# A change to a kernel

A Trainium2 kernel in Tile. Each change is traced through the code before it is run; then its result is given, and at the end why.

## The inputs

The reference program's inputs, by name, type and shape:

~~~text
x: float32 [4, 1024, 512]
ctx_768: float32 [4, 1024, 384]
L0_xattn_Wq: float32 [512, 1024]
L0_xattn_Wk: float32 [384, 1024]
L0_xattn_Wv: float32 [384, 1024]
L0_xattn_Wo: float32 [1024, 512]
L0_xattn_bo: float32 [512]
L0_xattn_gamma: float32 [512]
L0_xattn_beta: float32 [512]
L1_xattn_norm_w: float32 [512]
L1_xattn_wq: float32 [512, 512]
L1_xattn_wkv: float32 [384, 1024]
L1_xattn_wout: float32 [512, 512]
~~~

## The kernel

This version passes the check below. Lines that stand in the diff are not repeated here, as marked.

~~~python
from collections import deque
from contextlib import ExitStack
import numpy as np
import concourse.bass as bass
import concourse.tile as tile
from concourse import mybir
from concourse._compat import with_exitstack
from concourse.masks import make_identity
F32 = mybir.dt.float32
AF = mybir.ActivationFunctionType
ALU = mybir.AluOpType
AX = mybir.AxisListType
P = 128
S = 1024
NT = S // P
DQ = 512
NQ = DQ // P
DC = 384
NC_ = DC // P
H = 16
HD0 = 64
INNER = H * HD0
NPAIR = INNER // P
HD1 = 32
NGRP = DQ // P
FH = DQ // 2
EPS = 1e-5
EPS_L2 = 1e-12
class Units:
# ... lines 30 to 35 stand in the diff
        return sum(c for c, _ in self.todo)
# ... lines 37 to 51 stand in the diff
    x, c = a["x"], a["ctx_768"]
# ... lines 53 to 66 stand in the diff
        if turn[0]:
            nc.scalar.copy(dst, src)
        else:
# ... lines 70 to 75 stand in the diff
    for i, n in enumerate(("gamma", "beta", "norm_w")):
        nc.scalar.dma_start(cols[:, i, :], a[n])
    bo = const.tile([P, DQ], F32, name="bo")
    nc.scalar.dma_start(bo, a["bo"].partition_broadcast(P))
    cos = const.tile([P, NT, HD1], F32, name="cos")
    nc.scalar.dma_start(cos, a["cos"])
    sin = const.tile([P, NT, HD1], F32, name="sin")
    nc.scalar.dma_start(sin, a["sin"])
    def rsqrt(o, v):
        nc.gpsimd.tensor_tensor(o, v, nhalf[:, : v.shape[1]], ALU.pow)
    def context_units(b, ct):
        raws = {}
        def load(h):
            for t in range(4 * h, 4 * h + 4):
                raws[t] = sb.tile([P, DC], F32, tag="row", bufs=5, name=f"c_{b}_{t}")
                nc.sync.dma_start(raws[t], c[b, t * P : (t + 1) * P, :])
        def turn_over(h, k):
            if k == 0:
                ct.append(sb.tile([P, NC_, 512], F32, tag="ctxT", bufs=2, name=f"cT_{b}_{h}"))
            pp = bank(f"ptc_{b}_{h}_{k}")
            for t in range(4):
                nc.tensor.transpose(pp[:, t * P : (t + 1) * P], raws[4 * h + t][:, k * P : (k + 1) * P], ident)
            evac(ct[h][:, k, :], pp)
        res = []
        for h in range(2):
            res.append((0.0, lambda h=h: load(h)))
            res += [(0.45, lambda h=h, k=k: turn_over(h, k)) for k in range(NC_)]
        return res
    def norm_units(b, layer, hT, rows):
        got = {}
        def stats(h):
            src = rows(h)
            rs = sb.tile([P, 4], F32, tag="rs", bufs=2, name=f"rs{layer}_{b}_{h}")
            xn = []
            if layer == 0:
                mv = sb.tile([P, 4, 2], F32, tag="mv", bufs=2, name=f"mv_{b}_{h}")
                for t in range(4):
                    st = sb.tile([P, 6], F32, tag="st", bufs=2, name=f"st_{b}_{h}_{t}")
                    nc.vector.bn_stats(st, src[t])
                    nc.vector.bn_aggr(mv[:, t, :], st)
                ve = sb.tile([P, 4], F32, tag="ve", bufs=2, name=f"ve_{b}_{h}")
                nc.gpsimd.tensor_scalar(ve, mv[:, :, 1], 1.0, EPS, ALU.mult, ALU.add)
                rsqrt(rs, ve)
                for t in range(4):
                    nc.vector.tensor_scalar(
                        src[t], src[t], mv[:, t, 0:1], rs[:, t : t + 1], ALU.subtract, ALU.mult
                    )
                xn = src
            else:
                ss = sb.tile([P, 4], F32, tag="ve", bufs=2, name=f"ss_{b}_{h}")
                for t in range(4):
                    xn.append(sb.tile([P, DQ], F32, tag="row", bufs=5, name=f"xn_{b}_{h}_{t}"))
                    nc.scalar.activation(xn[t], src[t], AF.Square, accum_out=ss[:, t : t + 1])
                ms = sb.tile([P, 4], F32, tag="ms", bufs=2, name=f"ms_{b}_{h}")
                nc.gpsimd.tensor_scalar(ms, ss, 1.0 / DQ, EPS, ALU.mult, ALU.add)
                rsqrt(rs, ms)
                for t in range(4):
                    nc.vector.tensor_scalar_mul(xn[t], src[t], rs[:, t : t + 1])
            got[h] = xn
        def turn_over(h, k):
            if k == 0:
                hT.append(sb.tile([P, NQ, 512], F32, tag="hT", bufs=2, name=f"hT{layer}_{b}_{h}"))
            pp = bank(f"pth{layer}_{b}_{h}_{k}")
            for t in range(4):
                nc.tensor.transpose(pp[:, t * P : (t + 1) * P], got[h][t][:, k * P : (k + 1) * P], ident)
            if layer == 0:
                nc.scalar.activation(
                    hT[h][:, k, :], pp, AF.Identity, bias=cols[:, 1, k : k + 1], scale=cols[:, 0, k : k + 1]
                )
            else:
                nc.vector.tensor_scalar_mul(hT[h][:, k, :], pp, cols[:, 2, k : k + 1])
        return [
            [(0.0, lambda h=h: stats(h))] + [(0.45, lambda h=h, k=k: turn_over(h, k)) for k in range(NQ)]
            for h in range(2)
        ]
    def load_rows(b):
        def rows(h):
            res = []
            for t in range(4 * h, 4 * h + 4):
                r = sb.tile([P, DQ], F32, tag="row", bufs=5, name=f"xr_{b}_{t}")
                nc.sync.dma_start(r, x[b, t * P : (t + 1) * P, :])
                res.append(r)
            return res
        return rows
    def load_x(b, xt):
        for t in range(NT):
            xt.append(sb.tile([P, DQ], F32, tag="x", bufs=8, name=f"x_{b}_{t}"))
            nc.sync.dma_start(xt[t], x[b, t * P : (t + 1) * P, :])
            nc.gpsimd.tensor_add(xt[t], xt[t], bo)
    def add_units(xt, lhs, w, name, cs, then=None):
        n = len(cs)
        def one(t, i, pp=[None]):
            if i == 0:
                pp[0] = bank(f"{name}_{t}")
            nc.tensor.matmul(
                pp[0], lhs(cs[i])[:, t * P : (t + 1) * P], w(cs[i]), start=i == 0, stop=i == n - 1
            )
            if i == n - 1:
                nc.vector.tensor_add(xt[t], xt[t], pp[0])
                if then is not None:
                    then(t)
        return [[(0.86, lambda t=t, i=i: one(t, i)) for i in range(n)] for t in range(NT)]
    def pair_load(b, p):
        w = sb.tile([P, NQ + 2 * NC_, P], F32, tag="wpair", bufs=2, name=f"w_{b}_{p}")
        f = slice(p * P, (p + 1) * P)
        nc.sync.dma_start(w[:, :NQ, :], a["Wq"][:, f].rearrange("(n p) m -> p n m", p=P))
        nc.sync.dma_start(w[:, NQ : NQ + NC_, :], a["Wk"][:, f].rearrange("(n p) m -> p n m", p=P))
        nc.sync.dma_start(w[:, NQ + NC_ :, :], a["Wv"][:, f].rearrange("(n p) m -> p n m", p=P))
        return w
    def pair_units(b, p, w, hT, ct, res):
# ... lines 186 to 207 stand in the diff
            if t == 3:
                evac(res["v"][:, 4 * h : 4 * h + 4, :].rearrange("p t f -> p (t f)"), st["pp"])
        return (
            [(0.86, lambda h=h, k=k: project("kT", ct, NQ, NC_, h, k)) for h in range(2) for k in range(NC_)]
            + [(0.86, lambda h=h, k=k: project("qT", hT, 0, NQ, h, k)) for h in range(2) for k in range(NQ)]
            + [(0.66, lambda h=h, t=t: values(h, t)) for h in range(2) for t in range(4)]
        )
    BQ = 2
    r = [slice(j * HD0, (j + 1) * HD0) for j in range(2)]
    class Attention0:
        def __init__(self, b, units):
            self.b, self.u = b, units
            self.turned = None
            self.blocks = deque()
# ... lines 222 to 228 stand in the diff
                        sc[j][:, kb * 512 : (kb + 1) * 512],
                        pr["qT"][r[j], i * P : (i + 1) * P],
                        pr["kT"][r[j], kb * 512 : (kb + 1) * 512],
                        start=True,
                        stop=True,
                    )
            return sc
        def step(self, p, i, pr, us):
            n = f"{self.b}_{p}_{i}"
            sc = self.scores(p, i, pr)
            m = sb.tile([P, 2], F32, tag="m", bufs=3, name=f"m_{n}")
            l = sb.tile([P, 2], F32, tag="l", bufs=3, name=f"l_{n}")
            li = sb.tile([P, 2], F32, tag="li", bufs=3, name=f"li_{n}")
            e = [sb.tile([P, S], F32, tag="e", bufs=4, name=f"e0_{n}_{j}") for j in range(2)]
            def top(j):
                nc.vector.tensor_reduce(m[:, j : j + 1], sc[j], AX.X, ALU.max, negate=True)
# ... lines 245 to 266 stand in the diff
                HD0**-0.5,
                0.0,
                ALU.mult,
# ... lines 270 to 300 stand in the diff
                if i % BQ == BQ - 1:
                    self.blocks.append((p, i // BQ, pr))
                self.turned = None
        def product(self):
            p, q, pr = self.blocks.popleft()
# ... lines 306 to 333 stand in the diff
        f0, f1 = half * FH, (half + 1) * FH
        wk = sb.tile([P, NC_, 2, FH], F32, tag="wkv", bufs=1, name=f"wkv_{half}")
        for i in range(2):
            nc.sync.dma_start(
                wk[:, :, i, :], a["wkv"][:, i * DQ + f0 : i * DQ + f1].rearrange("(n p) m -> p n m", p=P)
            )
# ... lines 340 to 346 stand in the diff
            return ap.rearrange("p (t h d) -> p t h d", t=TH, d=HD1)
        def spread(ap):
            return ap.unsqueeze(2).to_broadcast([P, TH, FH // HD1, ap.shape[2]])
        def project(t0, i):
            if i == 0:
                tiles[t0] = [bank(f"{name}_p{t0}")]
            pp = tiles[t0][0]
            t = t0 + i
            for k in range(nk):
                nc.tensor.matmul(
                    pp[:, i * FH : (i + 1) * FH],
                    src[t // 4][:, k, (t % 4) * P : (t % 4 + 1) * P],
                    w(k),
                    start=k == 0,
                    stop=k == nk - 1,
# ... lines 362 to 425 stand in the diff
                    st["pp"][:, i * FH : (i + 1) * FH],
                    ct[t // 4][:, k, (t % 4) * P : (t % 4 + 1) * P],
                    wk[:, k, 1, :],
                    start=k == 0,
# ... lines 430 to 507 stand in the diff
        return w
    def flat(lists):
# ... lines 510 to 544 stand in the diff
            elif p % 2 == 0:
                if p == 2:
                    load_x(b, xt)
                i = p // 2 - 1
                wo[i] = wo_load(a["Wo"], i, f"wo0_{b}_{i}")
                outs = add_units(
                    xt,
                    lambda n: pairs[n]["vals"],
                    lambda n, i=i: wo[i][:, n % 2, :],
                    f"po0_{b}_{i}",
                    (p - 2, p - 1),
                )
# ... lines 557 to 621 stand in the diff
    work.add(tail)
    work.drain()
def _rope_tables():
    inv_freq = 1.0 / 10000.0 ** (np.arange(0, HD1, 2, dtype=np.float32) / HD1)
    freqs = np.einsum("i,j->ij", np.arange(S, dtype=np.float32), inv_freq)
    emb = np.concatenate([freqs, freqs], axis=-1)
    cos, sin = np.cos(emb).astype(np.float32), np.sin(emb).astype(np.float32)
    sin[:, : HD1 // 2] *= -1
    return [np.ascontiguousarray(v.reshape(NT, P, HD1).transpose(1, 0, 2)) for v in (cos, sin)]
def kernel(**inputs):
    import concourse.bacc as bacc
    from concourse.bass_utils import run_bass_kernel_spmd as run
    def by_feature(v):
        return np.ascontiguousarray(np.asarray(v).reshape(NQ, P).T)
    L0, L1 = "L0_xattn_", "L1_xattn_"
    given = {n: np.ascontiguousarray(inputs[n]) for n in ("x", "ctx_768")}
    given |= {n: np.ascontiguousarray(inputs[L0 + n]) for n in ("Wq", "Wk", "Wv", "Wo", "bo")}
    given |= {n: by_feature(inputs[L0 + n]) for n in ("gamma", "beta")}
    given |= {n: np.ascontiguousarray(inputs[L1 + n]) for n in ("wq", "wkv", "wout")}
    given["norm_w"] = by_feature(inputs[L1 + "norm_w"])
    given["cos"], given["sin"] = _rope_tables()
    nc = bacc.Bacc("TRN2", target_bir_lowering=False, num_devices=1)
    arrays = {f"in_{n}_dram": v for n, v in given.items()}
    aps = {n: nc.dram_tensor(f"in_{n}_dram", v.shape, F32, kind="ExternalInput").ap() for n, v in given.items()}
    out = nc.dram_tensor("out_0_dram", given["x"].shape, F32, kind="ExternalOutput").ap()
    with tile.TileContext(nc) as tc:
        xattn_kernel(tc, aps, out)
    r = run(nc, [arrays], core_ids=[0])
    return r.results[0]["out_0_dram"]
~~~

## The check

Each version is built for the chip and then run in the instruction-level simulator with its race detector on. The run must end, and the outputs must be finite and agree with the reference within bounds. A version can fail by a data race, a semaphore race, a deadlock, NaN or inf, wrong values, a read of memory that it has not written, or a refusal by the build. The simulator fills memory that was never written with NaN and refuses most reads of bytes that still belong to an earlier tile. Tile gives a tile its slot at its first write; tiles of one tag take their slots in the order in which the code first writes them, while other ready work may be reordered; a deadlock over slots is found when the kernel is built.

## Change 1, to the kernel above

~~~diff
--- before.py
+++ after.py
@@ -30,6 +30,7 @@
     def __init__(self):
         self.todo = deque()
         self.owed = 0.0
+        self.done = 0
     def add(self, units):
         self.todo.extend(units)
     def total(self):
@@ -37,15 +38,32 @@
     def fill(self, us):
         self.owed += us
         while self.todo and self.owed > 0:
-            c, f = self.todo.popleft()
-            f()
-            self.owed -= c
+            self.owed -= self.one()
         if not self.todo:
             self.owed = min(self.owed, 0.0)
+    def one(self):
+        c, f = self.todo.popleft()
+        f()
+        self.done += 1
+        return c
+    def end(self):
+        return self.done + len(self.todo)
+    def until(self, end):
+        while self.done < end:
+            self.owed -= self.one()
     def drain(self):
-        while self.todo:
-            self.todo.popleft()[1]()
+        self.until(self.end())
         self.owed = 0.0
+def weave(chains, lag):
+    res = []
+    for i in range(len(chains) + lag):
+        if i < len(chains):
+            res += chains[i][0]
+        if 0 < i <= len(chains):
+            res += chains[i - 1][1]
+        if i >= lag:
+            res += chains[i - lag][2]
+    return res
 @with_exitstack
 def xattn_kernel(ctx: ExitStack, tc: tile.TileContext, a: dict, out: bass.AP):
     nc = tc.nc
@@ -53,14 +71,15 @@
     B = x.shape[0]
     const = ctx.enter_context(tc.tile_pool(name="const", bufs=1))
     sb = ctx.enter_context(tc.tile_pool(name="sb", bufs=2))
-    ps_s = ctx.enter_context(tc.tile_pool(name="ps_s", bufs=2, space=bass.MemoryType.PSUM))
-    ps_t = ctx.enter_context(tc.tile_pool(name="ps_t", bufs=2, space=bass.MemoryType.PSUM))
-    ps_f = ctx.enter_context(tc.tile_pool(name="ps_f", bufs=2, space=bass.MemoryType.PSUM))
+    ps_s = ctx.enter_context(tc.tile_pool(name="ps_s", bufs=3, space=bass.MemoryType.PSUM))
+    ps_f = ctx.enter_context(tc.tile_pool(name="ps_f", bufs=1, space=bass.MemoryType.PSUM))
     ctx.enter_context(tc.manual_schedule())
+    def score(name, shape=(P, S)):
+        return ps_s.tile(list(shape), F32, tag="s", name=name)
+    which = {"n": 0, "one": False}
     def bank(name):
-        return ps_f.tile([P, 512], F32, tag="f", name=name)
-    def tbank(name):
-        return ps_t.tile([P, 512], F32, tag="t", name=name)
+        which["n"] = 1 if which["one"] else which["n"] ^ 1
+        return ps_f.tile([P, 512], F32, tag=f"f{which['n']}", name=name)
     turn = [0]
     def evac(dst, src):
         turn[0] ^= 1
@@ -70,6 +89,8 @@
             nc.vector.tensor_copy(dst, src)
     ident = const.tile([P, P], F32, name="ident")
     make_identity(nc, ident)
+    ones = const.tile([P, HD1], F32, name="ones")
+    nc.gpsimd.memset(ones, 1.0)
     nhalf = const.tile([P, 16], F32, name="nhalf")
     nc.gpsimd.memset(nhalf, -0.5)
     cols = const.tile([P, 3, NQ], F32, name="cols")
@@ -186,22 +207,22 @@
         n = f"{b}_{p}"
         def project(what, src, w0, nk, h, k, st={}):
             if h == 0 and k == 0:
-                res[what] = sb.tile([P, S], F32, tag="qk", bufs=6, name=f"{what}0_{n}")
+                res[what] = sb.tile([P, S], F32, tag="qk", bufs=8, name=f"{what}0_{n}")
             if k == 0:
                 st["pp"] = bank(f"p{what}0_{n}_{h}")
-            nc.tensor.matmul(st["pp"], w[:, w0 + k, :], src[h][:, k, :], start=k == 0, stop=k == nk - 1)
+            nc.tensor.matmul(st["pp"], w()[:, w0 + k, :], src[h][:, k, :], start=k == 0, stop=k == nk - 1)
             if k == nk - 1:
                 evac(res[what][:, h * 512 : (h + 1) * 512], st["pp"])
         def values(h, t, st={}):
             if h == 0 and t == 0:
-                res["v"] = sb.tile([P, NT, P], F32, tag="v", bufs=2, name=f"v0_{n}")
+                res["v"] = sb.tile([P, NT, P], F32, tag="v", bufs=3, name=f"v0_{n}")
             if t == 0:
                 st["pp"] = bank(f"pv0_{n}_{h}")
             for k in range(NC_):
                 nc.tensor.matmul(
                     st["pp"][:, t * P : (t + 1) * P],
                     ct[h][:, k, t * P : (t + 1) * P],
-                    w[:, NQ + NC_ + k, :],
+                    w()[:, NQ + NC_ + k, :],
                     start=k == 0,
                     stop=k == NC_ - 1,
                 )
@@ -222,7 +243,7 @@
             self.e, self.rb, self.eT = {}, {}, {}
         def scores(self, p, i, pr):
             n = f"{self.b}_{p}_{i}"
-            sc = [ps_s.tile([P, S], F32, tag="s", name=f"s0_{n}_{j}") for j in range(2)]
+            sc = [score(f"s0_{n}_{j}") for j in range(2)]
             for kb in range(2):
                 for j in range(2):
                     nc.tensor.matmul(
@@ -245,22 +266,21 @@
             def exp(j):
                 nc.scalar.activation(e[j], sc[j], AF.Exp, bias=m[:, j : j + 1], accum_out=l[:, j : j + 1])
             top(0)
-            self.turn_over(0, 0)
-            self.turn_over(0, 1)
+            self.turn_over(0)
             exp(0)
             top(1)
-            self.u.fill(us * 0.4)
-            self.turn_over(1, 0)
+            self.turned_evac(0)
+            self.u.fill(us * 0.5)
             exp(1)
-            self.u.fill(us * 0.4)
-            self.turn_over(1, 1)
+            self.turn_over(1)
+            self.turned_evac(1)
             whole = bool(self.blocks)
             self.turned_over()
-            self.u.fill(us * 0.2)
+            self.u.fill(us * 0.5)
             if whole:
                 self.product()
             nc.vector.reciprocal(li, l)
-            rb = sb.tile([P, P], F32, tag="rb", bufs=4, name=f"rb_{n}")
+            rb = sb.tile([P, P], F32, tag="rb", bufs=3, name=f"rb_{n}")
             nc.gpsimd.tensor_scalar(
                 rb.rearrange("p (j d) -> p j d", j=2),
                 li.unsqueeze(2).to_broadcast([P, 2, HD0]),
@@ -270,31 +290,29 @@
                 ALU.add,
             )
             self.turned = (p, i, pr, e, rb)
-        def turn_over(self, j, g):
+        def turn_over(self, j):
             if self.turned is None:
                 return
             p, i, pr, e, rb = self.turned
             key = (p, i // BQ)
-            if (j, g) == (0, 0) and i % BQ == 0:
+            if j == 0 and i % BQ == 0:
                 self.eT[key] = [
                     sb.tile([P, NT, BQ * P], F32, tag="big", bufs=4, name=f"eT_{self.b}_{p}_{i}_{jj}")
                     for jj in range(2)
                 ]
                 self.rb[key] = []
-            if (j, g) == (0, 0):
+            if j == 0:
                 self.rb[key].append(rb)
-            pp = tbank(f"pe_{self.b}_{p}_{i}_{j}_{g}")
-            for k in range(4):
-                nc.tensor.transpose(
-                    pp[:, k * P : (k + 1) * P], e[j][:, (4 * g + k) * P : (4 * g + k + 1) * P], ident
-                )
-            i0 = i % BQ
-            to = self.eT[key][j][:, 4 * g : 4 * g + 4, i0 * P : (i0 + 1) * P]
-            of = pp.rearrange("p (k q) -> p k q", q=P)
-            if g == 0:
-                nc.scalar.copy(to, of)
-            else:
-                nc.vector.tensor_copy(to, of)
+            pp = score(f"pe_{self.b}_{p}_{i}_{j}", (P, NT, P))
+            for k in range(NT):
+                nc.tensor.transpose(pp[:, k, :], e[j][:, k * P : (k + 1) * P], ident)
+            to = self.eT[key][j][:, :, i % BQ * P : (i % BQ + 1) * P]
+            self.pp = (to, pp)
+            nc.scalar.copy(to[:, :4], pp[:, :4])
+        def turned_evac(self, j):
+            if self.turned is not None:
+                to, pp = self.pp
+                nc.vector.tensor_copy(to[:, 4:], pp[:, 4:])
         def turned_over(self):
             if self.turned is not None:
                 p, i, pr, _, _ = self.turned
@@ -306,28 +324,27 @@
             n = f"{self.b}_{p}_{q}"
             eT = self.eT.pop((p, q))
             W = BQ * P
-            rT = tbank(f"rT_{n}")
+            av = bank(f"av_{n}")
             for k, rb in enumerate(self.rb.pop((p, q))):
-                nc.tensor.transpose(rT[:, k * P : (k + 1) * P], rb, ident)
-            rs = sb.tile([P, W], F32, tag="rTs", bufs=2, name=f"rTs_{n}")
-            nc.scalar.copy(rs, rT[:, :W])
-            av = bank(f"av_{n}")
+                nc.tensor.transpose(av[:, W + k * P : W + (k + 1) * P], rb, ident)
             for k in range(NT):
                 for j in range(2):
                     nc.tensor.matmul(
                         av[r[j], :W], pr["v"][:, k, r[j]], eT[j][:, k, :], start=k == 0, stop=k == NT - 1
                     )
             if q == 0:
-                pr["vals"] = sb.tile([P, S], F32, tag="vals", bufs=6, name=f"vals0_{self.b}_{p}")
-            nc.vector.tensor_mul(pr["vals"][:, q * W : (q + 1) * W], av[:, :W], rs)
-        def finish(self):
+                pr["vals"] = sb.tile([P, S], F32, tag="vals", bufs=5, name=f"vals0_{self.b}_{p}")
+            o = pr["vals"][:, q * W : (q + 1) * W]
+            nc.scalar.copy(o, av[:, W:])
+            nc.vector.tensor_mul(o, av[:, :W], o)
+        def finish(self, us):
             for j in range(2):
-                for g in range(2):
-                    self.turn_over(j, g)
-                    self.u.fill(0.9)
+                self.turn_over(j)
+                self.turned_evac(j)
+                self.u.fill(us * 0.25)
             self.turned_over()
             while self.blocks:
-                self.u.fill(1.8)
+                self.u.fill(us * 0.25)
                 self.product()
     TH = 2
     def half_load(half):
@@ -340,7 +357,7 @@
         wq = sb.tile([P, NQ, FH], F32, tag="wpair", bufs=2, name=f"wq1_{half}")
         nc.sync.dma_start(wq, a["wq"][:, f0:f1].rearrange("(n p) m -> p n m", p=P))
         return wk, wq
-    def rotated_units(dst, src, nk, w, name):
+    def rotated_chains(dst, src, nk, w, name):
         hd, nh = HD1 // 2, TH * FH // HD1
         tiles = {}
         def heads(ap):
@@ -362,64 +379,51 @@
                 )
             if i < TH - 1:
                 return
+            sq = sb.tile([P, TH * FH], F32, tag="sq", bufs=1, name=f"{name}_q{t0}")
+            nc.scalar.activation(sq, pp, AF.Square)
             c_, s_ = cos[:, t0 : t0 + TH, :], sin[:, t0 : t0 + TH, :]
-            t1 = sb.tile([P, TH * FH], F32, tag="t1", bufs=2, name=f"{name}_a{t0}")
-            t2 = sb.tile([P, TH * FH], F32, tag="t2", bufs=2, name=f"{name}_b{t0}")
+            t1 = sb.tile([P, TH * FH], F32, tag="t1", bufs=3, name=f"{name}_a{t0}")
+            t2 = sb.tile([P, TH * FH], F32, tag="t2", bufs=1, name=f"{name}_b{t0}")
             nc.vector.tensor_mul(heads(t1), heads(pp), spread(c_))
             nc.vector.tensor_mul(heads(t2)[:, :, :, :hd], heads(pp)[:, :, :, hd:], spread(s_[:, :, :hd]))
             nc.vector.tensor_mul(heads(t2)[:, :, :, hd:], heads(pp)[:, :, :, :hd], spread(s_[:, :, hd:]))
             nc.gpsimd.tensor_add(t1, t1, t2)
-            nc.gpsimd.tensor_mul(t2, t1, t1)
-            tiles[t0] = [t1, t2]
-        def lengths(t0):
-            t1, t2 = tiles[t0]
             ss = sb.tile([P, nh], F32, tag="ss", bufs=2, name=f"{name}_s{t0}")
-            nc.vector.tensor_reduce(ss, t2.rearrange("p (h d) -> p h d", d=HD1), AX.X, ALU.add)
+            nc.vector.tensor_reduce(ss, sq.rearrange("p (h d) -> p h d", d=HD1), AX.X, ALU.add)
             sm = sb.tile([P, nh], F32, tag="sm", bufs=2, name=f"{name}_m{t0}")
             nc.gpsimd.tensor_scalar_max(sm, ss, EPS_L2 * EPS_L2)
             ri = sb.tile([P, nh], F32, tag="ri", bufs=2, name=f"{name}_r{t0}")
             rsqrt(ri, sm)
-            nc.gpsimd.tensor_mul(
-                t2.rearrange("p (h d) -> p h d", d=HD1),
-                t1.rearrange("p (h d) -> p h d", d=HD1),
-                ri.unsqueeze(2).to_broadcast([P, nh, HD1]),
-            )
+            t1h = t1.rearrange("p (h d) -> p h d", d=HD1)
+            nc.gpsimd.tensor_mul(t1h, t1h, ri.unsqueeze(2).to_broadcast([P, nh, HD1]))
+            tiles[t0] = t1
         def turn_over(t0):
-            if t0 == 0:
-                dst.extend(sb.tile([P, S], F32, tag="qk", bufs=6, name=f"{name}_{g}") for g in range(2))
-            t2 = tiles.pop(t0)[1]
+            t1 = tiles.pop(t0)
             pt = bank(f"{name}_t{t0}")
             for g in range(2):
                 for i in range(TH):
                     nc.tensor.transpose(
                         pt[:, (g * TH + i) * P : (g * TH + i + 1) * P],
-                        t2[:, i * FH + g * P : i * FH + (g + 1) * P],
+                        t1[:, i * FH + g * P : i * FH + (g + 1) * P],
                         ident,
                     )
             nc.scalar.copy(dst[0][:, t0 * P : (t0 + TH) * P], pt[:, : TH * P])
             nc.vector.tensor_copy(dst[1][:, t0 * P : (t0 + TH) * P], pt[:, TH * P :])
         cost = 0.44 * nk
-        res = []
-        for t0 in range(0, NT + TH, TH):
-            if t0 < NT:
-                res.append((cost, lambda t0=t0: project(t0, 0)))
-            if t0 > 0:
-                res.append((0.0, lambda t0=t0: lengths(t0 - TH)))
-            if t0 < NT:
-                res.append((cost, lambda t0=t0: project(t0, 1)))
-            if t0 > 0:
-                res.append((0.45, lambda t0=t0: turn_over(t0 - TH)))
-        return res
-    def value_units(b, half, wk, ct, v):
+        return [
+            (
+                [(cost, lambda t0=t0, i=i: project(t0, i)) for i in range(TH)],
+                [],
+                [(0.45, lambda t0=t0: turn_over(t0))],
+            )
+            for t0 in range(0, NT, TH)
+        ]
+    def qk_tiles(name):
+        return [sb.tile([P, S], F32, tag="qk", bufs=8, name=f"{name}_{g}") for g in range(2)]
+    def value_chains(v, wk, ct, name):
         def one(t0, i, st={}):
-            if t0 == 0 and i == 0:
-                for g in range(2):
-                    v.append(
-                        sb.tile([P, NT, 4, 2, HD1], F32, tag="big", bufs=4, name=f"v1_{b}_{half}_{g}")
-                    )
-                    nc.gpsimd.memset(v[g][:, :, :, 1, :], 1.0)
             if i == 0:
-                st["pp"] = bank(f"pv1_{b}_{half}_{t0}")
+                st["pp"] = bank(f"{name}_{t0}")
             t = t0 + i
             for k in range(NC_):
                 nc.tensor.matmul(
@@ -430,78 +434,79 @@
                     stop=k == NC_ - 1,
                 )
             if i == TH - 1:
-                pv = st["pp"].rearrange("p (t g h d) -> p g t h d", t=TH, g=2, d=HD1)
-                nc.scalar.copy(v[0][:, t0 : t0 + TH, :, 0, :], pv[:, 0])
-                nc.vector.tensor_copy(v[1][:, t0 : t0 + TH, :, 0, :], pv[:, 1])
-        return [(1.3, lambda t0=t0, i=i: one(t0, i)) for t0 in range(0, NT, TH) for i in range(TH)]
+                pv = st["pp"].rearrange("p (t g d) -> p g t d", t=TH, g=2)
+                nc.scalar.copy(v[0][:, t0 : t0 + TH, :], pv[:, 0])
+                nc.vector.tensor_copy(v[1][:, t0 : t0 + TH, :], pv[:, 1])
+        return [([(1.3, lambda t0=t0, i=i: one(t0, i)) for i in range(TH)], [], []) for t0 in range(0, NT, TH)]
+    WQ = 256
     class Attention1:
         def __init__(self, b, units):
             self.b, self.u = b, units
             self.last = None
             self.av = None
-        def step(self, half, g, qb, k, kT, qT, v, res, us):
-            n = f"{self.b}_{half}_{g}_{qb}_{k}"
-            sc = [ps_s.tile([P, 2, 512], F32, tag="s", name=f"s1_{n}_{u}") for u in range(2)]
-            for j in range(4):
-                rr = slice(j * HD1, (j + 1) * HD1)
-                nc.tensor.matmul(
-                    sc[j // 2][:, j % 2, :],
-                    kT[g][rr, k * P : (k + 1) * P],
-                    qT[g][rr, qb * 512 : (qb + 1) * 512],
-                    start=True,
-                    stop=True,
-                )
+            self.both = [
+                sb.tile([P, 2, 4, WQ], F32, tag="big", bufs=4, name=f"both_{b}_{i}") for i in range(2)
+            ]
+            self.avs = sb.tile([P, 2, 2, WQ], F32, tag="big", bufs=4, name=f"avs_{b}")
+        def step(self, half, g, qb, kk, kT, qT, v, o, us):
+            n = f"{self.b}_{half}_{g}_{qb}_{kk}"
+            sc = [score(f"s1_{n}_{u}", (P, 2, 2, WQ)) for u in range(2)]
+            for c in range(2):
+                for j in range(4):
+                    rr = slice(j * HD1, (j + 1) * HD1)
+                    k = 2 * kk + c
+                    nc.tensor.matmul(
+                        sc[j // 2][:, j % 2, c, :],
+                        kT[g][rr, k * P : (k + 1) * P],
+                        qT[g][rr, qb * WQ : (qb + 1) * WQ],
+                        start=True,
+                        stop=True,
+                    )
             es = []
             for u in range(2):
-                e = sb.tile([P, 2, 512], F32, tag="e", bufs=4, name=f"e1_{n}_{u}")
+                e = sb.tile([P, 2, 2, WQ], F32, tag="e", bufs=4, name=f"e1_{n}_{u}")
                 nc.scalar.activation(e, sc[u], AF.Exp, scale=float(np.sqrt(np.float32(HD1))))
                 es.append(e)
-            self.product()
+            divide = self.product()
+            both = self.both[kk // 2][:, kk % 2]
+            for u in range(2):
+                nc.vector.tensor_add(both[:, 2 * u : 2 * u + 2, :], es[u][:, :, 0, :], es[u][:, :, 1, :])
+            if divide is not None:
+                divide()
             self.u.fill(us)
-            self.last = (half, g, qb, k, v, es, res)
+            self.last = (half, g, qb, kk, v, es, o)
         def product(self):
             if self.last is None:
-                return
-            half, g, qb, k, v, es, res = self.last
+                return None
+            half, g, qb, kk, v, es, o = self.last
             n = f"{self.b}_{half}_{g}_{qb}"
-            if k == 0:
-                self.av = [tbank(f"av1_{n}_{u}") for u in range(2)]
-            for j in range(4):
-                u, rr = j // 2, slice(j % 2 * 2 * HD1, (j % 2 + 1) * 2 * HD1)
-                nc.tensor.matmul(
-                    self.av[u][rr, :],
-                    v[g][:, k, j].rearrange("p c d -> p (c d)"),
-                    es[u][:, j % 2, :],
-                    start=k == 0,
-                    stop=k == NT - 1,
-                )
-            if k == NT - 1:
-                self.divide(half, g, qb, res)
+            if kk == 0:
+                self.av = ps_f.tile([P, 2, WQ], F32, tag="f0", name=f"av1_{n}")
+            first, end = kk == 0, kk == NT // 2 - 1
+            for c in range(2):
+                for j in range(4):
+                    rr = slice(j * HD1, (j + 1) * HD1)
+                    nc.tensor.matmul(
+                        self.av[rr, 0, :],
+                        v[g][:, 2 * kk + c, rr],
+                        es[j // 2][:, j % 2, c, :],
+                        start=first and c == 0,
+                        stop=end and c == 1,
+                    )
+            if end:
+                for i in range(NT // 2):
+                    for j in range(4):
+                        rr = slice(j * HD1, (j + 1) * HD1)
+                        nc.tensor.matmul(
+                            self.av[rr, 1, :], ones, self.both[i // 2][:, i % 2, j], start=i == 0, stop=i == 3
+                        )
+                s = self.avs[:, qb % 2]
+                nc.scalar.copy(s, self.av)
+                def divide():
+                    nc.vector.reciprocal(s[:, 1, :], s[:, 1, :])
+                    nc.vector.tensor_mul(o[g][:, qb * WQ : (qb + 1) * WQ], s[:, 0, :], s[:, 1, :])
             self.last = None
-        def divide(self, half, g, qb, res):
-            n = f"{self.b}_{half}_{g}_{qb}"
-            if qb == 0:
-                res.append(sb.tile([P, S], F32, tag="vals", bufs=6, name=f"o1_{self.b}_{half}_{g}"))
-            o = res[-1]
-            got = []
-            for u in range(2):
-                s = sb.tile([P, 512], F32, tag="avs", bufs=2, name=f"avs_{n}_{u}")
-                if u == 0:
-                    nc.vector.tensor_copy(s, self.av[u])
-                else:
-                    nc.scalar.copy(s, self.av[u])
-                got.append(s)
-            rc = [sb.tile([P, 512], F32, tag="rc", bufs=2, name=f"rc_{n}_{u}") for u in range(2)]
-            for j in range(4):
-                u, r0 = j // 2, j % 2 * 2 * HD1
-                nc.vector.reciprocal(rc[u][r0 : r0 + HD1], got[u][r0 + HD1 : r0 + 2 * HD1])
-            for j in range(4):
-                u, r0 = j // 2, j % 2 * 2 * HD1
-                nc.gpsimd.tensor_mul(
-                    o[j * HD1 : (j + 1) * HD1, qb * 512 : (qb + 1) * 512],
-                    got[u][r0 : r0 + HD1],
-                    rc[u][r0 : r0 + HD1],
-                )
+            return divide if end else None
     def wo_load(src, i, name):
         w = sb.tile([P, 2, DQ], F32, tag="wo", bufs=2, name=name)
         nc.sync.dma_start(w, src[i * 2 * P : (i + 1) * 2 * P, :].rearrange("(n p) m -> p n m", p=P))
@@ -510,35 +515,39 @@
         return [u for lst in lists for u in lst]
     def prepare_units(b):
         st = {"ct": [], "hT": [], "pairs": [{} for _ in range(NPAIR)]}
+        w = {}
         def load():
-            st["w"] = pair_load(b, 0)
-        def first():
-            return pair_units(b, 0, st["w"], st["hT"], st["ct"], st["pairs"][0])
+            w[0] = pair_load(b, 0)
+        def project(p):
+            def begin():
+                if p + 1 < NPAIR:
+                    w[p + 1] = pair_load(b, p + 1)
+            return [(0.0, begin)] + pair_units(b, p, lambda: w[p], st["hT"], st["ct"], st["pairs"][p])
+        st["project"] = project
         norms = norm_units(b, 0, st["hT"], load_rows(b))
-        units = [(0.0, load)] + context_units(b, st["ct"]) + flat(norms)
-        return st, units, first
+        return st, [(0.0, load)] + context_units(b, st["ct"]) + flat(norms)
     work = Units()
-    st, units, first = prepare_units(0)
+    st, units = prepare_units(0)
     work.add(units)
-    work.drain()
-    work.add(first())
+    work.add(st["project"](0))
     work.drain()
     tail = []
     for b in range(B):
         ct, hT, pairs = st["ct"], st["hT"], st["pairs"]
         xt = []
         att = Attention0(b, work)
-        w = {}
         wo = {}
+        last = []
         for p in range(NPAIR):
-            if p + 1 < NPAIR:
-                w[p + 1] = pair_load(b, p + 1)
-                proj = pair_units(b, p + 1, w[p + 1], hT, ct, pairs[p + 1])
-            else:
-                proj = []
+            if b == 0 and p == 0:
+                work.add(st["project"](1))
+            if p + 2 < NPAIR:
+                work.add(st["project"](p + 2))
+            elif p == 6:
                 wk, wq = half_load(0)
-                kT = []
-                proj = rotated_units(kT, ct, NC_, lambda k, wk=wk: wk[:, k, 0, :], f"k1_{b}_0")
+                kT = qk_tiles(f"k1_{b}_0")
+                qT = qk_tiles(f"q1_{b}_0")
+                work.add(weave(rotated_chains(kT, ct, NC_, lambda k, wk=wk: wk[:, k, 0, :], f"k1_{b}_0"), 2))
             other = []
             if p < 2:
                 other = tail[p * len(tail) // 2 : (p + 1) * len(tail) // 2]
@@ -557,65 +566,87 @@
                 other = flat(outs[:4])
             else:
                 other = flat(outs[4:])
-            work.add(proj)
-            left = sum(c for c, _ in other)
+            if p == NPAIR - 1:
+                wo[3] = wo_load(a["Wo"], 3, f"wo0_{b}_3")
+                outs = add_units(
+                    xt, lambda n: pairs[n]["vals"], lambda n: wo[3][:, n % 2, :], f"po0_{b}_3", (6, 7)
+                )
+                xnT = []
+                norms = norm_units(b, 1, xnT, lambda h: xt[4 * h : 4 * h + 4])
+                last = flat(outs[:4]) + norms[0][:1]
+                v = []
+                def begin():
+                    v.extend(sb.tile([P, NT, P], F32, tag="v", bufs=3, name=f"v1_{b}_0_{g}") for g in range(2))
+                other = other + [(0.0, begin)] + weave(value_chains(v, wk, ct, f"pv1_{b}_0"), 0)
+            left = sum(c for c, _ in other + last)
+            keep = 4.0 if p == 6 else 0.0
             for i in range(NT):
                 if i == 2:
                     work.add(other)
-                    left = 0.0
-                att.step(p, i, pairs[p], (work.total() + left) / (NT - i))
-            work.drain()
-        wo[3] = wo_load(a["Wo"], 3, f"wo0_{b}_3")
-        wo1 = [wo_load(a["wout"], i, f"wo1_{b}_{i}") for i in range(2)]
-        outs = add_units(
-            xt, lambda n: pairs[n]["vals"], lambda n: wo[3][:, n % 2, :], f"po0_{b}_3", (6, 7)
-        )
-        att.finish()
-        xnT = []
-        norms = norm_units(b, 1, xnT, lambda h: xt[4 * h : 4 * h + 4])
-        v, qT = [], []
-        values = value_units(b, 0, wk, ct, v)
-        work.add(flat(outs[:4]))
-        work.add(norms[0][:1])
-        work.add(flat(outs[4:]))
-        work.add(norms[0][1:] + norms[1][:1])
-        work.add(values[:4])
-        work.add(norms[1][1:])
-        work.add(rotated_units(qT, xnT, NQ, lambda k: wq[:, k, :], f"q1_{b}_0"))
-        work.add(values[4:])
+                    left -= sum(c for c, _ in other)
+                if i == 6:
+                    work.add(last)
+                    left -= sum(c for c, _ in last)
+                att.step(p, i, pairs[p], (work.total() + left - keep) / (NT - i))
+            if p != NPAIR - 2:
+                work.drain()
+        wk1, wq1 = half_load(1)
+        qT_ch = rotated_chains(qT, xnT, NQ, lambda k: wq[:, k, :], f"q1_{b}_0")
+        kT1 = qk_tiles(f"k1_{b}_1")
+        qT1 = qk_tiles(f"q1_{b}_1")
+        k1_ch = rotated_chains(kT1, ct, NC_, lambda k: wk1[:, k, 0, :], f"k1_{b}_1")
+        q1_ch = rotated_chains(qT1, xnT, NQ, lambda k: wq1[:, k, :], f"q1_{b}_1")
+        chains = [(k1_ch[0][0] + norms[0][1:], [], k1_ch[0][2]), qT_ch[0], qT_ch[1], k1_ch[1]]
+        work.add(weave(chains, 2))
+        att.finish(work.total() * 0.7)
         work.drain()
+        which["one"] = True
         att1 = Attention1(b, work)
-        o = []
-        first = None
+        o = [
+            sb.tile([P, S], F32, tag="vals", bufs=5, name=f"o1_{b}_{g}") if g < 2 else None
+            for g in range(4)
+        ]
         for half in range(2):
+            n = 0
             if half == 0:
-                wk1, wq1 = half_load(1)
-                kT1, qT1, v1 = [], [], []
-                work.add(rotated_units(kT1, ct, NC_, lambda k: wk1[:, k, 0, :], f"k1_{b}_1"))
-                work.add(value_units(b, 1, wk1, ct, v1))
-                work.add(rotated_units(qT1, xnT, NQ, lambda k: wq1[:, k, :], f"q1_{b}_1"))
-            elif b + 1 < B:
-                st, units, first = prepare_units(b + 1)
-                work.add(units)
-            n = 0
-            for g in range(2):
-                for qb in range(2):
-                    for k in range(NT):
-                        if n == 8 and first is not None:
-                            work.drain()
-                            work.add(first())
-                        att1.step(half, g, qb, k, kT, qT, v, o, work.total() / (32 - n))
+                v1 = sb.tile([P, 2, NT, P], F32, tag="big", bufs=4, name=f"v1_{b}_1")
+                v1 = [v1[:, g] for g in range(2)]
+                work.add(flat(outs[4:]) + norms[1][:1])
+                chains = [(k1_ch[2][0] + norms[1][1:], [], k1_ch[2][2]), qT_ch[2], qT_ch[3], k1_ch[3]]
+                work.add(weave(chains, 2))
+                early = work.end()
+                vs = value_chains(v1, wk1, ct, f"pv1_{b}_1")
+                work.add(weave([c for cs in zip(q1_ch, vs) for c in cs], 2))
+            else:
+                for g in range(2, 4):
+                    o[g] = sb.tile([P, S], F32, tag="vals", bufs=5, name=f"o1_{b}_{g}")
+                wo1 = [wo_load(a["wout"], i, f"wo1_{b}_{i}") for i in range(2)]
+                if b + 1 < B:
+                    st, units = prepare_units(b + 1)
+                    work.add(units)
+                work.add(
+                    flat(add_units(xt, lambda n: o[n], lambda n: wo1[0][:, n % 2, :], f"po1_{b}_0", (0, 1)))
+                )
+                if b + 1 < B:
+                    work.add(st["project"](0) + st["project"](1))
+            for qb in range(S // WQ):
+                for g in range(2):
+                    for kk in range(NT // 2):
+                        if half == 0 and n == 16:
+                            work.until(early)
+                        att1.step(half, g, qb, kk, kT, qT, v, o[2 * half :], work.total() / (32 - n))
                         n += 1
             work.drain()
             kT, qT, v = kT1, qT1, v1
-        att1.product()
+        att1.product()()
+        which["one"] = False
         tail = flat(
             add_units(
                 xt,
                 lambda n, o=o: o[n],
-                lambda n, wo1=wo1: wo1[n // 2][:, n % 2, :],
-                f"po1_{b}",
-                (0, 1, 2, 3),
+                lambda n, wo1=wo1: wo1[1][:, n % 2, :],
+                f"po1_{b}_1",
+                (2, 3),
                 then=lambda t, b=b, xt=xt: nc.sync.dma_start(out[b, t * P : (t + 1) * P, :], xt[t]),
             )
         )
~~~

### Trace

1. Hunks in order.
 - `Units` gains `done`, `one`, `end`, `until`; `weave` is new.
 - PSUM: `ps_s` bufs 3; `ps_f` bufs 1 with tags f0/f1; `ps_t` goes. `ones` [P,32] is added.
 - `pair_units`: `w()` late bound, qk bufs 8, v bufs 3.
 - Attention0: eT transposes go to a score slot; rb bufs 3; rT moves into `av[:, W:]`; vals bufs 5.
 - Rotation: lengths from `sq`, t1 bufs 3, t2 bufs 1.
 - Values lose their ones columns.
 - Attention1: 256 queries, two key chunks, `both`, `avs`, av on f0.
 - Driver: projection two pairs ahead, new weaving, `until(early)`.

2. PSUM space: a score slot is 1024 fp32, two banks. 3×2 + f0 + f1 = 8 banks, exactly full.

3. SBUF in bytes.
 - Old tags that change: qk 24576, v 8192, rb 2048, vals 24576, t1 4096, t2 4096, rTs 2048, avs 4096, rc 4096 = 77824.
 - New: qk 32768, v 12288, rb 1536, vals 20480, t1 6144, t2 2048, sq 2048, ones 128 = 77440.
 - `big` stays 8192 a slot: `both` is 2·4·256·4 = 8192, and `avs` is 4096.
 - Unchanged: row 10240, ctxT 12288, hT 16384, x 16384, wpair 10240, e 16384, big 32768, wkv 6144, wo 8192, small tags 992, const 4736 = 134752. The new total is 212192, against about 208 KiB. It fits, 384 bytes below the version before.

4. Can the three score slots lock in Attention0? `scores` takes A and B. `turn_over(0)` takes C. `exp(0)` is emitted before `turn_over(1)`, so A is free for it. The next step needs B (after `exp(1)`) and C (after `turned_evac(0)`). All releases precede in program order. `pp[:, :4]` and `pp[:, 4:]` are different banks, so the ScalarE and VectorE copies are apart.

5. Can f0/f1 lock? An open filler group on f0 followed by two `product` calls would ask for f0 again. Products come every second step. The thinnest pace is b=0, p=1: 6·0.86+8·0.86+8·0.66 = 17.3 µs over 8 steps, 4.3 per two steps. An opened q group has 3·0.86 = 2.6 left, and overshoot is at most 0.86, so it closes. At p=6, (12.4+6.9−4)/8 gives 3.8 per two steps against 1.32 left. `finish` holds a single block after a drain. In Attention1 `which["one"]` pins fillers to f1 and av has f0.

6. `av` in Attention0: rb transposes fill columns 256..511, then the matmuls start in columns 0..255. By the Trainium skill's PSUM page, `first_mm` clears bits and not data, so the transposed values survive. j=0 and j=1 write different quadrants. `nc.scalar.copy(o, av[:, W:])`, then `tensor_mul(o, av[:, :W], o)`, has one PSUM input; it is legal.

7. rb with 3: rb0, rb1 and rb2 live at step 3; `product` precedes the creation of rb3. eT: two blocks of two tiles fill four slots; block q is consumed at step 2q+3, before block q+2 appears at 2q+5.

8. v with 3: at p, pair p+2's v takes the slot of pair p−1, whose last product is at i=1. Its first write comes after 12 µs of projections plus four value units, while only about 4 to 6 µs are filled by then. At p=7 `begin` is queued at i==2, after pair 6's last product.

9. qk with 8: pairs p, p+1, p+2 use 6. Then pairs 6, 7 plus kT and qT use 8. kT1 is first written before qT in the woven order, but after the last scores, so slots from pairs 6 and 7 are free. In half 1 the next batch's four join kT1 and qT1.

10. vals with 5: vals7 reuses vals2, done at p=5. o0..o3 reuse 3, 4, 5, 6; 6 is last read by `outs[4:]` in half 0. Next batch's fourth takes o2's slot, after the tail drained at p=1.

11. Weights: `begin` of project p+1 loads w[p+2] over w[p], whose units precede it. wkv has one slot: `half_load(1)` follows the drain ending p=7, which covers the k1 weave and the values. wo[3] takes wo[1]'s slot, finished at p=5.

12. `weave` with lag 2: chain i projects before chain i−2 turns, so three t1 tiles live, matching bufs 3. With lag 0 the turn lists are empty. `sq` uses unrotated values; the rotation pairs d with d+16 at one angle, so the length is kept.

13. Is xt complete when normalised? `last` enters at i==6. It reads columns 0..511 of vals7, written at i=3 and i=5. Rows 4..7 wait for `outs[4:]`, after `finish`. `qT_ch[0]` and `[1]` read only `xnT[0]`, built in the chain before. Columns 512 and up of qT are needed from n=16, and `work.until(early)` forces them.

14. Attention1 scores: do row tiles share a bank? `sc[j // 2][:, j % 2, c, :]` gives each j its own 512-word bank, with c inside it. Within a score tile, each bank sees one row tile. The skill's tensor page allows output column tiles at 0/32/64/96, which `rr` uses for av with K=128.

15. `both`: kk=3 is written after `product()` of kk=2; its sums are read in the next step's `product()`, before that step's `tensor_add` overwrites kk=0. The `ones` matmuls start in column range 256.. of a quadrant whose first half is already complete, so clearing bits harms nothing. Index j agrees: `2*u + j%2`.

16. `avs` half qb%2 serves both g, yet each `divide()` is emitted in the same step as its copy, and Tile orders the next copy. The last half-0 divide runs before the first half-1 `fill`, so `o[1]` is whole for po1_0. The slice `o[2 * half :]` is held in `last`, hence the right tile. The final `product()()` has kk=3, so it returns a function.

17. `big` in Attention1: two `both`, one `avs`, one v1 = 4, after both eT blocks are consumed; the next batch's eT follow the last divide.

18. The riskiest new accesses are the filler banks with one slot each under interleaved products, closed by the pace in step 5, and the shared av/sum bank, closed by step 15. No fault is found; a pass is forecast, with residual risk in pacing and the nearly full SBUF.

Verdict before the run: it passes the check (chance of passing: 87 in 100).

### Result

The version passed the check. It also gave the right result on a Trainium2 chip.

## Why change 1 passed

A near version deadlocked:

~~~text
DeadlockException: Deadlock detected!
Tile wkv_1_4274 (needed by I-4275, InstDMACopy from kernel.py::354) is waiting for a slot of tag 'wkv' of pool 'sb' (bufs=1); all of that tag's slots are held by wkv_0_3233.
Tile v1_0_0_1_3790 (needed by I-3826, InstTensorCopy from kernel.py::439) is waiting for a slot of tag 'v' of pool 'sb' (bufs=3); all of that tag's slots are held by v0_0_6_2525, v0_0_7_3007, v1_0_0_0_3789.
Tile pe_0_7_0_0_3860 (needed by I-3861, InstMatmult from kernel.py::308) is waiting for a slot of tag 's' of pool 'ps_s' (bufs=3); all of that tag's slots are held by pe_0_6_7_1_3828, s0_0_7_1_0_3846, s0_0_7_1_1_3847.
[cut]
~~~

From that version to this one (the hunks that bear on the fault; 6 others are left out):

~~~diff
--- before.py
+++ after.py
@@ -542,7 +549,4 @@
                 qT = qk_tiles(f"q1_{b}_0")
                 work.add(weave(rotated_chains(kT, ct, NC_, lambda k, wk=wk: wk[:, k, 0, :], f"k1_{b}_0"), 2))
-            else:
-                v = [sb.tile([P, NT, P], F32, tag="v", bufs=3, name=f"v1_{b}_0_{g}") for g in range(2)]
-                work.add(weave(value_chains(v, wk, ct, f"pv1_{b}_0"), 1))
             other = []
             if p < 2:
@@ -572,5 +575,10 @@
                 norms = norm_units(b, 1, xnT, lambda h: xt[4 * h : 4 * h + 4])
                 last = flat(outs[:4]) + norms[0][:1]
-                left += sum(c for c, _ in last)
+                v = []
+                def begin():
+                    v.extend(sb.tile([P, NT, P], F32, tag="v", bufs=3, name=f"v1_{b}_0_{g}") for g in range(2))
+                other = other + [(0.0, begin)] + weave(value_chains(v, wk, ct, f"pv1_{b}_0"), 0)
+            left = sum(c for c, _ in other + last)
+            keep = 4.0 if p == 6 else 0.0
             for i in range(NT):
                 if i == 2:
~~~

The easiest place to break was the three-slot tag `v` at p=7. Pair 6's block (6,3) is queued in step i=0, after `whole` is read, so its `product()` comes only in step i=1. Until then `v0_0_6` and `v0_0_7` are both needed, which leaves one free slot for two `v1` tiles.

The near version added `value_chains` before the step loop. `v1_0_0_0_3789` took the third slot, and `v1_0_0_1_3790`, needed by the TensorCopy I-3826, waited. That copy is `nc.vector.tensor_copy(v[1]...)`. VectorE keeps the written order here, by `tc.manual_schedule()`. Likely the later `turned_evac` of `pe_0_6_7_1_3828` stood behind it, so that score slot stayed held. `pe_0_7_0_0_3860` then found no slot, and the product that frees `v0_0_6_2525` lies after it: a cycle. The `wkv_1_4274` wait is likely a consequence, since stalled value matmuls still read `wkv_0_3233`.

The passing version puts `begin` and the values into `other`, which `work.add(other)` queues at i==2, after that product. The rule, from the task and the message, for an engine whose order `tc.manual_schedule()` fixes: a tile gets its slot at its first write, and that write must not stand ahead, on its engine, of work needed to free that slot.

The trace in hindsight. Step 8 decided it: `begin` "is queued at i==2, after pair 6's last product", which is at i=1.

Step 5 is false in "The thinnest pace is b=0, p=1". That pace is 17.32/8 = 2.17 µs a step, 4.33 per two; p=6 is thinner, (12.36+6.88−4)/8 = 1.91 and 3.81 per two, as the step's own later figure shows. Its conclusion stands, since 3.81 exceeds the 1.32 left.

Step 18 ranked the filler banks and the shared sum bank as riskiest and passed over the `v` slots, where the near version broke. The result settles the doubts about pacing and the nearly full SBUF: the build found space and no cycle, and the chip run was right.

To carry over. When prefetched work takes slots of a small shared tag, find the step that emits the last read of each old tile, counting any software-pipeline delay, and check that the new tiles' first writes are emitted after it.
